# Attention tile pipeline reworked: head masks moved from the transposed keys to the transposed queries, key transpose hoisted one tile ahead, state update and tile prefetch reordered

A Trainium2 kernel in raw Bass, reviewed for correctness before it was run.

## The reference

~~~python
import numpy as np
import jax
import jax.numpy as jnp
def _softmax(x, axis=-1):
    return jax.nn.softmax(x, axis=axis)
def _gelu(x):
    return jax.nn.gelu(x, approximate=True)
def _silu(x):
    return jax.nn.silu(x)
def _sigmoid(x):
    return jax.nn.sigmoid(x)
def _layernorm(x, axis=-1, eps=1e-05):
    m = jnp.mean(x, axis=axis, keepdims=True)
    v = jnp.var(x, axis=axis, keepdims=True)
    return (x - m) / jnp.sqrt(v + eps)
def _scatter_add(tgt, idx, src, axis=0):
    return tgt.at[idx].add(src)
def _segment_sum(src, seg, n):
    return jax.ops.segment_sum(src, seg, n)
kernel_name = 'mk_seq_postln_d1_jaxref_r4_9938ad'
def setup_inputs(seed: int=0):
    np.random.seed(seed)
    _w = jnp.asarray
    def _L0_attn_setup():
        import jax, jax.numpy as jnp
        import numpy as np
        DIM = 256
        HEADS = 16
        HEAD_DIM = DIM // HEADS
        SCALE = float(HEAD_DIM ** (-0.25))
        ROPE_BASE = 10000.0
        def apply_rope(x):
            B, N, H, D = x.shape
            half = D // 2
            inv_freq = 1.0 / ROPE_BASE ** (jnp.arange(half, dtype=jnp.float32) / half)
            freqs = jnp.arange(N, dtype=jnp.float32)[:, None] * inv_freq[None, :]
            cos = jnp.cos(freqs)[None, :, None, :].astype(x.dtype)
            sin = jnp.sin(freqs)[None, :, None, :].astype(x.dtype)
            x1, x2 = (x[..., :half], x[..., half:])
            return jnp.concatenate([x1 * cos - x2 * sin, x1 * sin + x2 * cos], axis=-1)
        key = jax.random.key(seed)
        k1, k2, k3 = jax.random.split(key, 3)
        x = jax.random.normal(k1, (4, 1024, DIM), dtype=jnp.float32)
        w_qkv = jax.random.normal(k2, (DIM, 3 * DIM), dtype=jnp.float32) * 0.02
        w_out = jax.random.normal(k3, (DIM, DIM), dtype=jnp.float32) * 0.02
        return {'x': x, 'w_qkv': w_qkv, 'w_out': w_out}
    _L0_attn_in = _L0_attn_setup()
    def _L0_ffn_setup():
        import jax, jax.numpy as jnp
        import numpy as np
        TOP_K = 32
        TEMPERATURE = 1.0
        PARAM_SCALE = 0.02
        def _compose_weight(logits, A, B):
            vals, idx = jax.lax.top_k(logits, TOP_K)
            w = jax.nn.softmax(vals / TEMPERATURE)
            A_sel = A[idx]
            B_sel = B[idx]
            return jnp.einsum('k,kir,kro->io', w, A_sel, B_sel)
        key = jax.random.key(seed)
        ks = jax.random.split(key, 7)
        B, S, D, F, P, R = (2, 256, 256, 1024, 64, 64)
        x = jax.random.normal(ks[0], (B, S, D), dtype=jnp.float32)
        fc1_A = jax.random.normal(ks[1], (P, D, R), dtype=jnp.float32) * PARAM_SCALE
        fc1_B = jax.random.normal(ks[2], (P, R, F), dtype=jnp.float32) * PARAM_SCALE
        fc2_A = jax.random.normal(ks[3], (P, F, R), dtype=jnp.float32) * PARAM_SCALE
        fc2_B = jax.random.normal(ks[4], (P, R, D), dtype=jnp.float32) * PARAM_SCALE
        fc1_logits = jax.random.normal(ks[5], (P,), dtype=jnp.float32)
        fc2_logits = jax.random.normal(ks[6], (P,), dtype=jnp.float32)
        return {'x': x, 'fc1_A': fc1_A, 'fc1_B': fc1_B, 'fc2_A': fc2_A, 'fc2_B': fc2_B, 'fc1_logits': fc1_logits, 'fc2_logits': fc2_logits}
    _L0_ffn_in = _L0_ffn_setup()
    _d = {'L0_attn_x': _L0_attn_in['x'], 'L0_attn_w_qkv': _L0_attn_in['w_qkv'], 'L0_attn_w_out': _L0_attn_in['w_out'], 'L0_ffn_fc1_A': _L0_ffn_in['fc1_A'], 'L0_ffn_fc1_B': _L0_ffn_in['fc1_B'], 'L0_ffn_fc2_A': _L0_ffn_in['fc2_A'], 'L0_ffn_fc2_B': _L0_ffn_in['fc2_B'], 'L0_ffn_fc1_logits': _L0_ffn_in['fc1_logits'], 'L0_ffn_fc2_logits': _L0_ffn_in['fc2_logits']}
    _x0 = _d['L0_attn_x']
    _d['L0_attn_x'] = jax.random.normal(jax.random.fold_in(jax.random.key(seed), 1), (8, 1024, 256), dtype=_x0.dtype)
    del _x0
    return _d
def reference(L0_attn_x, L0_attn_w_qkv, L0_attn_w_out, L0_ffn_fc1_A, L0_ffn_fc1_B, L0_ffn_fc2_A, L0_ffn_fc2_B, L0_ffn_fc1_logits, L0_ffn_fc2_logits):
    def _L0_attn_ref(x, w_qkv, w_out):
        import jax, jax.numpy as jnp
        import numpy as np
        DIM = 256
        HEADS = 16
        HEAD_DIM = DIM // HEADS
        SCALE = float(HEAD_DIM ** (-0.25))
        ROPE_BASE = 10000.0
        def apply_rope(x):
            B, N, H, D = x.shape
            half = D // 2
            inv_freq = 1.0 / ROPE_BASE ** (jnp.arange(half, dtype=jnp.float32) / half)
            freqs = jnp.arange(N, dtype=jnp.float32)[:, None] * inv_freq[None, :]
            cos = jnp.cos(freqs)[None, :, None, :].astype(x.dtype)
            sin = jnp.sin(freqs)[None, :, None, :].astype(x.dtype)
            x1, x2 = (x[..., :half], x[..., half:])
            return jnp.concatenate([x1 * cos - x2 * sin, x1 * sin + x2 * cos], axis=-1)
        B, N, D = x.shape
        qkv = x @ w_qkv
        q, k, v = jnp.split(qkv, 3, axis=-1)
        q = q.reshape(B, N, HEADS, HEAD_DIM)
        k = k.reshape(B, N, HEADS, HEAD_DIM)
        v = v.reshape(B, N, HEADS, HEAD_DIM)
        q = apply_rope(q)
        k = apply_rope(k)
        q = jax.nn.elu(q * SCALE) + 1.0
        k = jax.nn.elu(k * SCALE) + 1.0
        qT = jnp.moveaxis(q, 1, 0)
        kT = jnp.moveaxis(k, 1, 0)
        vT = jnp.moveaxis(v, 1, 0)
        kv0 = jnp.zeros((B, HEADS, HEAD_DIM, HEAD_DIM), dtype=q.dtype)
        ks0 = jnp.zeros((B, HEADS, HEAD_DIM), dtype=q.dtype)
        def step(carry, qkv_t):
            kv, ks = carry
            qt, kt, vt = qkv_t
            kv = kv + jnp.einsum('bhd,bhm->bhdm', kt, vt)
            ks = ks + kt
            denom = jnp.maximum(jnp.einsum('bhd,bhd->bh', qt, ks), 1e-06)
            out_t = jnp.einsum('bhd,bhdm->bhm', qt, kv) / denom[..., None]
            return ((kv, ks), out_t)
        _, outT = jax.lax.scan(step, (kv0, ks0), (qT, kT, vT))
        out = jnp.moveaxis(outT, 0, 1).reshape(B, N, D)
        return out @ w_out
    def _L0_ffn_ref(x, fc1_A, fc1_B, fc2_A, fc2_B, fc1_logits, fc2_logits):
        import jax, jax.numpy as jnp
        import numpy as np
        TOP_K = 32
        TEMPERATURE = 1.0
        PARAM_SCALE = 0.02
        def _compose_weight(logits, A, B):
            vals, idx = jax.lax.top_k(logits, TOP_K)
            w = jax.nn.softmax(vals / TEMPERATURE)
            A_sel = A[idx]
            B_sel = B[idx]
            return jnp.einsum('k,kir,kro->io', w, A_sel, B_sel)
        W1 = _compose_weight(fc1_logits, fc1_A, fc1_B)
        W2 = _compose_weight(fc2_logits, fc2_A, fc2_B)
        h = jax.nn.gelu(jnp.einsum('bsd,df->bsf', x, W1))
        return jnp.einsum('bsf,fd->bsd', h, W2)
    x = L0_attn_x
    x = _layernorm(x + _L0_attn_ref(x, L0_attn_w_qkv, L0_attn_w_out), axis=-1)
    x = _layernorm(x + _L0_ffn_ref(x, L0_ffn_fc1_A, L0_ffn_fc1_B, L0_ffn_fc2_A, L0_ffn_fc2_B, L0_ffn_fc1_logits, L0_ffn_fc2_logits), axis=-1)
    return x
_drawn_inputs = setup_inputs
def setup_inputs(seed=0):
    import zlib
    import numpy as np
    out = dict(_drawn_inputs(seed))
    spreads = {}
    factors = {'L0_attn_w_qkv': 6.397,
     'L0_attn_w_out': 6.432,
     'L0_ffn_fc1_A': 8.0,
     'L0_ffn_fc1_B': 8.0,
     'L0_ffn_fc2_A': 8.0,
     'L0_ffn_fc2_B': 8.0,
     'L0_ffn_fc1_logits': 8.0,
     'L0_ffn_fc2_logits': 8.0}
    for name, (base, spread) in spreads.items():
        noise = np.random.default_rng([zlib.crc32(name.encode()), seed]).standard_normal(out[name].shape)
        drawn = base * np.exp(spread * noise) if base else spread * noise
        out[name] = jnp.asarray(drawn.astype(out[name].dtype))
    for name, factor in factors.items():
        out[name] = (out[name] * factor).astype(out[name].dtype)
    return out
~~~

## The kernel before

This version passed the check below.

Parts that the change does not touch are left out, as marked.

~~~python
from contextlib import ExitStack
import concourse.bass as bass
from concourse import mybir
F32 = mybir.dt.float32
F32R = mybir.dt.float32r
U32 = mybir.dt.uint32
ALU = mybir.AluOpType
ACT = mybir.ActivationFunctionType
AX = mybir.AxisListType
P = 128
BATCH, SEQ, DIM = 8, 1024, 256
HEADS, HD = 16, 16
HALF = 64
TILES = BATCH * SEQ // P
TILES_PER_SEQ = SEQ // P
KT = DIM // P
FFN = 1024
PRIMS, TOPK, RANK = 64, 32, 64
PAIRS = TOPK // 2
SLOTS = 4
ROUNDS = PAIRS // SLOTS
GROUP = 4
GROUPS = TILES // GROUP
FB = FFN // P
RING = 4
SPLITS = 2
LN_EPS = 1e-5
DEN_MIN = 1e-6
NEG = -3.0e38
CONSTS = dict(tri=P, tri_rest=P, score_mask=HALF, head_mask=P, ident=P, even=1, odd=1)
def const_columns():
    at, out = 0, {}
    for name, n in CONSTS.items():
        out[name] = (at, at + n)
        at += n
    return out, at
def build_program(nc, xT, x, w_qkv, w_out, consts, rope_table, logits, factors, out):
    with ExitStack() as ctx:
        def sb(name, shape, dt=F32):
            return ctx.enter_context(nc.sbuf_tensor(name, shape, dt))
        def sem(name):
            return ctx.enter_context(nc.semaphore(name))
        psum = ctx.enter_context(nc.psum_tensor("psum", [P, 8, 512], F32))
# ... lines 44 to 46 left out
        const_sb = sb("const_sb", [P, ncols])
        def const(name):
            return const_sb[:, cols[name][0]:cols[name][1]]
        wqkv_hl = sb("wqkv_hl", [P, 2, KT, 3 * DIM], F32R)
# ... lines 51 to 61 left out
        xT_in = sb("xT_in", [P, 2, DIM])
        rope_tab = sb("rope_tab", [P, TILES_PER_SEQ, 2 * HD])
        scratch = sb("scratch", [P, 5, 2 * DIM])
        rope_cos, rope_sin, roped, feat_exp, feat_relu = (scratch[:, i] for i in range(5))
        feat = sb("feat", [P, 2, 2 * DIM])
        v_pad = sb("v_pad", [P, 2, HEADS, 2 * HD])
        den_prod = sb("den_prod", [P, DIM])
        den = sb("den", [P, HEADS])
        den_max = sb("den_max", [P, HEADS])
        den_inv = sb("den_inv", [P, HEADS])
        q_norm = sb("q_norm", [P, DIM])
        qT = sb("qT", [P, KT, P])
        kT = sb("kT", [P, 2, KT, P])
        state_sb = sb("state_sb", [P, 2, KT, P])
        scores_sb = sb("scores_sb", [P, 4, 4, HALF])
        oT = sb("oT", [P, KT, P])
        fence_out = sb("fence_out", [P, 1])
        stats1 = sb("stats1", [P, TILES, 6])
        mean1 = sb("mean1", [P, TILES])
        moment_sum, moment_dif, moment_m2, moment_var, moment_sq = (
            scratch[:, 4, i * TILES:(i + 1) * TILES] for i in range(5))
        var1 = sb("var1", [P, TILES])
        exponent = sb("exponent", [P, TILES])
        rstd1 = sb("rstd1", [P, TILES])
        slot = sb("slot", [P, SLOTS, DIM + FFN])
# ... lines 87 to 107 left out
        b_v = b_o[:, DIM:2 * DIM]
        b_scores = psum[:, 4:8, :]
        b_kT, b_qT = bank[6][:, 0:DIM], bank[7][:, 0:DIM]
        def flat(a):
            return a.rearrange("p a d -> p (a d)")
        s_logits, s_const, s_rope, s_wout = (sem(n) for n in (
            "logits_loaded", "const_loaded", "rope_loaded", "wout_loaded"))
        s_wqkv = [sem(f"wqkv_loaded{k}") for k in range(KT)]
        s_xin = [sem("xin_loaded0"), sem("xin_loaded1")]
        s_res = [sem("residual_loaded0"), sem("residual_loaded1")]
        s_slot = [sem(f"slot_loaded{s}") for s in range(SLOTS)]
        (topk_step, topk_done, top_exp_done, top_w_done, bcast_ready, factor_w_ready, zeroed, w_high, w_low) = (
            sem(n) for n in ("topk_step", "topk_done", "top_exp_done", "top_w_done", "bcast_ready",
                             "factor_w_ready", "zeroed", "w_high", "w_low"))
        (x_high, x_low, qk_ready, v_ready, qk_used, v_used, roped_ready, exp_done, relu_done, feat_ready,
         carry_ready, ksum_ready, ksum_used, den_done, den_max_done, den_inv_done, qnorm_ready,
         state_ready, mid_ready, acc_done, own_done, kT_psum, qT_psum, kT_ready, qT_ready, scores_ready,
         scores_masked, o_ready, o_high, o_used, o_low, y_ready, y_used, stats1_ready) = (sem(n) for n in (
             "x_high", "x_low", "qk_ready", "v_ready", "qk_used", "v_used", "roped_ready", "exp_done", "relu_done",
             "feat_ready", "carry_ready", "ksum_ready", "ksum_used", "den_done", "den_max_done", "den_inv_done",
             "qnorm_ready", "state_ready", "mid_ready", "acc_done", "own_done", "kT_psum", "qT_psum",
             "kT_ready", "qT_ready", "scores_ready", "scores_masked", "o_ready", "o_high", "o_used", "o_low",
             "y_ready", "y_used", "stats1_ready"))
        (factor_high, factor_low, pair_summed, moment_step, w1_high, w1_low, w2_high, w2_low, var1_ready,
         rstd1_ready) = (sem(n) for n in (
             "factor_high", "factor_low", "pair_summed", "moment_step", "w1_high", "w1_low",
             "w2_high", "w2_low", "var1_ready", "rstd1_ready"))
        (x1_ready, x1_copied, x1T_psum, x1T_high, x1T_low, h_psum, h_act, h_low, y2_psum, y2_added,
         stats2_ready, var2_ready, rstd2_ready, result_ready, stored) = (sem(n) for n in (
             "x1_ready", "x1_copied", "x1T_psum", "x1T_high", "x1T_low", "h_psum", "h_act",
             "h_low", "y2_psum", "y2_added", "stats2_ready", "var2_ready", "rstd2_ready", "result_ready",
             "stored"))
        block = ctx.enter_context(nc.Block())
        def tile_loop(engine, step):
            step(0, 0, 1)
            with engine.Fori(1, TILES // 2 - 1) as i:
                step(2 * i - 1, 1, i)
                step(2 * i, 0, i + 1)
            for t in range(TILES - 3, TILES):
                step(t, t % 2, t // 2 + 1)
        def at(t, least):
            return t >= least if isinstance(t, int) else least <= 1
        def before(t, end):
            return t < end if isinstance(t, int) else True
        def group_loop(engine, step):
            step(0, True, True)
            with engine.Fori(1, GROUPS - 2) as g:
                step(g, True, True)
            step(GROUPS - 2, True, False)
            step(GROUPS - 1, False, False)
        def starts_late(g):
            return not isinstance(g, int) or g > 0
        @block.sync
        def _(sp):
            tokens = x.rearrange("(t p) d -> t p d", p=P)
            def load_tile(t, p):
                sp.dma_start(xT_in[:, p, :], xT[bass.ds(t, 1)].rearrange("a p c -> (a p) c")).then_inc(s_xin[p], 16)
                sp.dma_start(flat(stream[:, bass.ds(t, 1), :]), tokens[bass.ds(t, 1)].rearrange("a p c -> (a p) c"))\
                    .then_inc(s_res[p], 16)
            sp.dma_start(logit_sb[:], logits).then_inc(s_logits, 16)
            qkv_rows = w_qkv.rearrange("(k p) n -> p k n", p=P)
            for k in range(KT):
                sp.dma_start(raw_qkv[:, k * 3 * DIM:(k + 1) * 3 * DIM], qkv_rows[:, k, :]).then_inc(s_wqkv[k], 16)
                load_tile(k, k)
            sp.dma_start(const_sb[:], consts).then_inc(s_const, 16)
            sp.dma_start(rope_tab[:], rope_table).then_inc(s_rope, 16)
            sp.dma_start(raw_out.rearrange("p (k n) -> p k n", k=KT), w_out.rearrange("(k p) n -> p k n", p=P))\
                .then_inc(s_wout, 16)
            def gather(fc, n, s, first):
                if not first:
                    sp.wait_ge(factor_low, fc * PAIRS + n - SLOTS + 1)
                for half in range(2):
                    k = sp.value_load(top_idx[fc:fc + 1, bass.ds(2 * n + half, 1)], min_val=0, max_val=PRIMS - 1)
                    sp.dma_start(slot[half * RANK:(half + 1) * RANK, s, :],
                                 factors[fc][bass.ds(k, 1)].rearrange("a r c -> (a r) c")).then_inc(s_slot[s], 16)
            sp.wait_ge(topk_done, 1)
            sp.wait_ge(w_low, KT + 1)
            for s in range(SLOTS):
                gather(0, s, s, True)
            def next_tile(t, p):
                sp.wait_ge(x_low, t - 1)
                load_tile(t, p)
            with sp.Fori(1, TILES // 2) as i:
                next_tile(2 * i, 0)
                next_tile(2 * i + 1, 1)
            with sp.Fori(1, ROUNDS) as r:
                for s in range(SLOTS):
                    gather(0, r * SLOTS + s, s, False)
            for s in range(SLOTS):
                gather(1, s, s, False)
            def copy_x1(g):
                sp.wait_ge(x1_ready, (g + 1) * GROUP)
                if starts_late(g):
                    sp.wait_ge(x1T_psum, 2 * g)
                sp.dma_start(x1_group, stream[:, bass.ds(g * GROUP, GROUP), :]).then_inc(x1_copied, 16)
            copy_x1(0)
            with sp.Fori(1, ROUNDS) as r:
                for s in range(SLOTS):
                    gather(1, r * SLOTS + s, s, False)
            result_out = out.rearrange("(g t p) d -> g p t d", t=GROUP, p=P)
            def group_step(g, has_next, has_third):
                if has_next:
                    copy_x1(g + 1)
                sp.wait_ge(result_ready, g + 1)
                sp.dma_start(result_out[bass.ds(g, 1)].rearrange("a p t d -> p (a t) d"),
                             stream[:, bass.ds(g * GROUP, GROUP), :]).then_inc(stored, 16)
            group_loop(sp, group_step)
            sp.wait_ge(stored, 16 * GROUPS)
        @block.gpsimd
        def _(pool):
            def rope_sum(n):
                pool.wait_ge(qk_used, n + 1)
                if at(n, 1):
                    pool.wait_ge(relu_done, n)
                nc.gpsimd.tensor_tensor(roped, rope_cos, rope_sin, ALU.add).then_inc(roped_ready, 1)
            def split_x(n, p):
                pool.wait_ge(x_high, n + 1)
                nc.gpsimd.tensor_tensor(xT_low[:, p], xT_in[:, p], xT_high[:, p].bitcast(F32),
                                        ALU.subtract).then_inc(x_low, 1)
            def split_o(n):
                pool.wait_ge(o_used, n + 1)
                if at(n, 1):
                    pool.wait_ge(y_ready, n)
                nc.gpsimd.tensor_tensor(oT_low, oT[:], oT_high.bitcast(F32), ALU.subtract).then_inc(o_low, 1)
            def step(t, parity, number):
                if before(t, TILES - 1):
                    rope_sum(t + 1)
# ... lines 235 to 248 left out
            nc.gpsimd.tensor_tensor(rstd1[:], var1[:], exponent[:], ALU.pow).then_inc(rstd1_ready, 1)
            with pool.Fori(0, GROUPS) as g:
                pool.wait_ge(var2_ready, g + 1)
                nc.gpsimd.tensor_tensor(rstd2[:], var2[:], exponent[:, 0:GROUP], ALU.pow).then_inc(rstd2_ready, 1)
        @block.scalar
        def _(act):
            copy = nc.scalar.activation
            def split_x(n, p, loads):
                act.wait_ge(s_xin[p], 16 * loads)
                if not (isinstance(n, int) and n < 2):
                    act.wait_ge(v_ready, n - 1)
                copy(xT_high[:, p], xT_in[:, p], ACT.Copy).then_inc(x_high, 1)
            def move_v(n, p):
                act.wait_ge(v_ready, n + 1)
                if isinstance(n, int) and n < 2:
                    act.wait_ge(zeroed, 2)
                dst = v_pad[:, p].rearrange("k (a b) c -> k a (b c)", b=2)
                dst = dst.rearrange("k a (b c) -> k a b c", c=HD)[:, :, 0:4:3, :]
                copy(dst, b_v.rearrange("k (a b c) -> k a b c", b=2, c=HD), ACT.Copy).then_inc(v_used, 1)
            def features(n):
                act.wait_ge(roped_ready, n + 1)
                if at(n, 1):
                    act.wait_ge(feat_ready, n)
                copy(feat_exp, roped, ACT.Exp).then_inc(exp_done, 1)
                copy(feat_relu, roped, ACT.Relu).then_inc(relu_done, 1)
            def move_o(n):
                act.wait_ge(o_ready, n + 1)
                if at(n, 1):
                    act.wait_ge(y_ready, n)
                o = b_o[:, 0:DIM].rearrange("p (k n) -> p k n", k=KT)
                copy(oT_high, o, ACT.Copy).then_inc(o_high, 1)
                copy(oT[:], o, ACT.Copy).then_inc(o_used, 1)
            def step(t, parity, number):
                if at(t, 1):
                    move_o(t - 1)
                act.wait_ge(kT_psum, t + 1)
                k = b_kT.rearrange("p (k n) -> p k n", k=KT)
                copy(kT[:, 0], k, ACT.Copy, scale=const("even")).then_inc(kT_ready, 1)
                copy(kT[:, 1], k, ACT.Copy, scale=const("odd")).then_inc(kT_ready, 1)
                if before(t, TILES - 1):
                    features(t + 1)
                    move_v(t + 1, 1 - parity)
                act.wait_ge(qT_psum, t + 1)
                copy(qT[:], b_qT.rearrange("p (k n) -> p k n", k=KT), ACT.Copy).then_inc(qT_ready, 1)
                if before(t, TILES - 3):
                    split_x(t + 3, 1 - parity, number + 2 if parity == 1 else number + 1)
            split_x(0, 0, 1)
            for k in range(KT):
                act.wait_ge(s_wqkv[k], 16)
                copy(wqkv_hl[:, 0, k, :], raw_qkv[:, k * 3 * DIM:(k + 1) * 3 * DIM], ACT.Copy).then_inc(w_high, 1)
            split_x(1, 1, 1)
            act.wait_ge(s_wout, 16)
            copy(wout_hl[:, 0].rearrange("p k n -> p (k n)"), raw_out, ACT.Copy).then_inc(w_high, 1)
            act.wait_ge(s_const, 16)
            act.wait_ge(topk_done, 1)
            nc.scalar.activation(top_exp[:], top_val[:], ACT.Exp, bias=neg_max[:, 0:1],
                                 accum_out=top_sum[:]).then_inc(top_exp_done, 1)
            features(0)
            move_v(0, 0)
            split_x(2, 0, 2)
            tile_loop(act, step)
            def move_x1T(g, first_bank):
                for k in range(KT):
                    act.wait_ge(x1T_psum, 2 * g + k + 1)
                    copy(x1T_hl[:, 0, k, :], bank[first_bank + k], ACT.Copy).then_inc(x1T_high, 1)
            def split_factors(fc, n, s):
                act.wait_ge(s_slot[s], 32 * (fc * ROUNDS + n + 1))
                pair = fc * PAIRS + n * SLOTS + s
                if not (isinstance(n, int) and fc == 0 and n == 0 and s < SPLITS):
                    act.wait_ge(pair_summed, pair - SPLITS + 1)
                copy(factor_hl[:, 0, s % SPLITS, DIM:], slot[:, s, DIM:], ACT.Copy)
                copy(factor_hl[:, 0, s % SPLITS, 0:DIM], slot[:, s, 0:DIM], ACT.Copy,
                     scale=factor_w[:, fc, bass.ds(n * SLOTS + s, 1)]).then_inc(factor_high, 1)
            act.wait_ge(factor_w_ready, 1)
            for s in range(SLOTS):
                split_factors(0, 0, s)
                if s == SPLITS - 1:
                    move_o(TILES - 1)
            with act.Fori(1, ROUNDS) as n:
                for s in range(SLOTS):
                    split_factors(0, n, s)
            for s in range(SLOTS):
                split_factors(1, 0, s)
                if s == 0:
                    act.wait_ge(pair_summed, PAIRS)
                copy(w1_hl[:, 0, s // 2, s % 2 * 512:(s % 2 + 1) * 512], bank[s], ACT.Copy).then_inc(w1_high, 1)
            move_x1T(0, 0)
            with act.Fori(1, ROUNDS) as n:
                for s in range(SLOTS):
                    split_factors(1, n, s)
            act.wait_ge(pair_summed, 2 * PAIRS)
            for k in range(2):
                copy(w2_hl[:, 0, 4 * k:4 * k + 4, :].rearrange("p (c f) n -> p c (f n)", c=2),
                     psum[:, 4 + 2 * k:6 + 2 * k, :], ACT.Copy).then_inc(w2_high, 1)
            def group_step(g, has_next, has_third):
                for f in range(FB):
                    act.wait_ge(h_psum, g * FB + f + 1)
                    if f == 0 and starts_late(g):
                        act.wait_ge(y2_psum, g * GROUP)
                    copy(hT_hl[:, 0, f, :], bank[f % RING], ACT.Gelu_apprx_tanh)
                    if f >= 2 or starts_late(g):
                        act.wait_ge(h_low, g * FB + f - 1)
                    copy(gelu_out[:, f % 2], bank[f % RING], ACT.Gelu_apprx_tanh).then_inc(h_act, 1)
                if has_next:
                    move_x1T(g + 1, 4)
            group_loop(act, group_step)
        @block.vector
        def _(dve):
# ... lines 357 to 367 left out
            for r in range(TOPK // 8):
# ... lines 369 to 371 left out
                if r < TOPK // 8 - 1:
                    chained(nc.vector.match_replace(logit_sb[:], top_val[:, eight], logit_sb[:], NEG))
            nc.vector.tensor_scalar(neg_max[:], top_val[:, 0:1], -1.0, None, ALU.mult).then_inc(topk_done, 1)
            for k in range(KT):
                dve.wait_ge(w_high, k + 1)
# ... lines 377 to 380 left out
            def rope(n):
                dve.wait_ge(qk_ready, n + 1)
                if at(n, 1):
                    dve.wait_ge(roped_ready, n)
                qk = b_qk.rearrange("p (h c) -> p h c", c=HD)
                position = n % TILES_PER_SEQ
                cos = rope_tab[:, bass.ds(position, 1), 0:HD].broadcast_to([P, 2 * HEADS, HD])
                nc.vector.tensor_tensor(rope_cos.rearrange("p (h c) -> p h c", c=HD), qk, cos, ALU.mult)
                half = HD // 2
                for i, (a, b) in enumerate(((0, half), (half, 0))):
                    sin = rope_tab[:, bass.ds(position, 1), HD + a:HD + a + half].broadcast_to([P, 2 * HEADS, half])
                    last = nc.vector.tensor_tensor(rope_sin.rearrange("p (h c) -> p h c", c=HD)[:, :, a:a + half],
                                                   qk[:, :, b:b + half], sin, ALU.mult)
                last.then_inc(qk_used, 1)
            def finish_features(n, p):
                dve.wait_ge(exp_done, n + 1)
                dve.wait_ge(relu_done, n + 1)
                nc.vector.scalar_tensor_tensor(out=feat[:, p, :], in0=feat_exp, scalar=1.0, in1=feat_relu,
                                               op0=ALU.min, op1=ALU.add).then_inc(feat_ready, 1)
            def mask_state(which):
                return nc.vector.tensor_tensor(
                    state_sb[:, which], b_state.rearrange("p (k n) -> p k n", k=KT),
                    const("head_mask").unsqueeze(1).broadcast_to([P, KT, P]), ALU.mult)
            def carry(t, new_sequence):
                if at(t, 1):
                    dve.wait_ge(state_ready, 2 * t)
                if new_sequence is True:
                    nc.vector.memset(b_acc, 0.0).then_inc(topk_step, 1)
                    dve.wait_ge(topk_step, steps[0] + 1)
                elif new_sequence is not None:
                    with dve.If_eq(dve.to_reg(new_sequence % (TILES_PER_SEQ // 2)), 0):
                        nc.vector.memset(b_acc, 0.0)
                        nc.vector.drain()
                mask_state(0).then_inc(carry_ready, 1)
            def fence(semaphore, value):
                dve.wait_ge(semaphore, value)
                nc.vector.tensor_copy(fence_out[:], const("even"))
            def moments(stats, n, base, mean, var, signal):
                v = nc.vector
                v.tensor_tensor(moment_sum[:, 0:n], stats[:, :, 1], stats[:, :, 4], ALU.add)
                v.tensor_tensor(moment_dif[:, 0:n], stats[:, :, 1], stats[:, :, 4], ALU.subtract)
                v.tensor_tensor(moment_m2[:, 0:n], stats[:, :, 2], stats[:, :, 5], ALU.add).then_inc(moment_step, 1)
                dve.wait_ge(moment_step, base + 1)
                v.tensor_scalar(mean[:], moment_sum[:, 0:n], 0.5, None, ALU.mult)
                v.tensor_tensor(moment_sq[:, 0:n], moment_dif[:, 0:n], moment_dif[:, 0:n], ALU.mult)
                v.tensor_scalar(moment_var[:, 0:n], moment_m2[:, 0:n], 1.0 / DIM, LN_EPS, ALU.mult, ALU.add)\
# ... lines 427 to 430 left out
            def layer_norm1(n, p, loads):
# ... lines 432 to 436 left out
                nc.vector.bn_stats(flat(stats1[:, bass.ds(n, 1), :]), row).then_inc(stats1_ready, 1)
            def step(t, parity, number):
                if isinstance(t, int):
                    carry(t, True if t == 0 else None)
                else:
                    carry(t, number - 1 if parity == 0 else None)
                dve.wait_ge(ksum_ready, t + 1)
                nc.vector.tensor_tensor(den_prod[:], feat[:, parity, 0:DIM], b_ksum, ALU.mult).then_inc(ksum_used, 1)
                dve.wait_ge(ksum_used, t + 1)
                nc.vector.tensor_reduce(den[:], den_prod[:].rearrange("p (h c) -> p h c", c=HD), AX.X, ALU.add)\
                    .then_inc(den_done, 1)
                dve.wait_ge(den_done, t + 1)
                nc.vector.tensor_scalar(den_max[:], den[:], DEN_MIN, None, ALU.max).then_inc(den_max_done, 1)
                dve.wait_ge(den_max_done, t + 1)
                nc.vector.reciprocal(den_inv[:], den_max[:]).then_inc(den_inv_done, 1)
                dve.wait_ge(den_inv_done, t + 1)
                nc.vector.tensor_tensor(q_norm[:].rearrange("p (h c) -> p h c", c=HD),
                                        feat[:, parity, 0:DIM].rearrange("p (h c) -> p h c", c=HD),
                                        den_inv[:].unsqueeze(2).broadcast_to([P, HEADS, HD]), ALU.mult).then_inc(qnorm_ready, 1)
                if before(t, TILES - 1):
                    finish_features(t + 1, 1 - parity)
                if at(t, 1):
                    layer_norm1(t - 1, 1 - parity, number if parity == 1 else number - 1)
                dve.wait_ge(state_ready, 2 * t + 1)
                mask_state(1).then_inc(mid_ready, 1)
                for part in range(2):
                    dve.wait_ge(scores_ready, 2 * t + part + 1)
                    tiles = slice(2 * part, 2 * part + 2)
                    nc.vector.tensor_tensor(
# ... lines 466 to 565 left out
        def _(pe):
            mm = nc.tensor.matmul
            def split_product(to, left, right, start=True, first=True, last=True):
                terms = ((0, 0), (0, 1), (1, 0))
                for i, (a, b) in enumerate(terms):
                    product = mm(to, left[a], right[b], start=start and first and i == 0,
                                 stop=(last and i == 2) or not start, skip_group_check=not start)
                return product
            def project_qk(n, p, ks=range(KT)):
                pe.wait_ge(x_high, n + 1)
                pe.wait_ge(x_low, n + 1)
                if at(n, 1):
                    pe.wait_ge(qk_used, n)
                for k in ks:
# ... lines 580 to 584 left out
            def project_v(n, p):
                if at(n, 1):
                    pe.wait_ge(v_used, n)
                    if not (isinstance(n, int) and n == 1):
                        pe.wait_ge(o_used, n - 1)
                for k in range(KT):
                    last = split_product(b_v, (xT_high[:, p, k * P:(k + 1) * P], xT_low[:, p, k * P:(k + 1) * P]),
                                         (wqkv_hl[:, 0, k, 2 * DIM:], wqkv_hl[:, 1, k, 2 * DIM:]),
                                         first=(k == 0), last=(k == KT - 1))
                last.then_inc(v_ready, 1)
            def output_projection(t):
                pe.wait_ge(o_high, t + 1)
                pe.wait_ge(o_low, t + 1)
                if at(t, 1):
                    pe.wait_ge(y_used, t)
                for k in range(KT):
                    last = split_product(b_y[:, 0:DIM], (oT_high[:, k, :], oT_low[:, k, :]),
                                         (wout_hl[:, 0, k, :], wout_hl[:, 1, k, :]), first=(k == 0), last=(k == KT - 1))
                last.then_inc(y_ready, 1)
            def add_to_state(half, parity, before_last=None):
                rows = slice(half * HALF, (half + 1) * HALF)
                values = v_pad[rows, parity].rearrange("k (a b) c -> k a (b c)", b=2)
                values = values.rearrange("k a (b c) -> k a b c", c=HD)[:, :, 0:4:3, :]
                for k in range(KT):
                    if k == KT - 1 and before_last is not None:
                        before_last()
                    last = mm(b_state[:, k * P:(k + 1) * P], feat[rows, parity, DIM + k * P:DIM + (k + 1) * P],
                              values[:, 4 * k:4 * k + 4], start=False, stop=True, skip_group_check=True)
                last.then_inc(state_ready, 1)
            def transpose(to, src):
                for k in range(KT):
                    last = nc.tensor.transpose(to[:, k * P:(k + 1) * P], src[:, k * P:(k + 1) * P], const("ident"))
                return last
            def step(t, parity, number):
                pe.wait_ge(feat_ready, t + 1)
                pe.wait_ge(carry_ready, t + 1)
                mm(b_ksum, const("tri"), feat[:, parity, DIM:2 * DIM], start=False, stop=True,
                   skip_group_check=True).then_inc(ksum_ready, 1)
                transpose(b_kT, feat[:, parity, DIM:2 * DIM]).then_inc(kT_psum, 1)
                if before(t, TILES - 1):
                    project_v(t + 1, 1 - parity)
                pe.wait_ge(ksum_used, t + 1)
                pe.wait_ge(v_used, t + 1)
                add_to_state(0, parity)
                if at(t, 1):
                    output_projection(t - 1)
                pe.wait_ge(qnorm_ready, t + 1)
                transpose(b_qT, q_norm).then_inc(qT_psum, 1)
                if before(t, TILES - 2):
                    project_qk(t + 2, parity, (0,))
                pe.wait_ge(kT_ready, 2 * t + 2)
                pe.wait_ge(qT_ready, t + 1)
                for part in range(2):
                    for h in range(4):
                        for half in range(2):
                            span = slice(half * HALF, (half + 1) * HALF)
                            for r in (2 * part, 2 * part + 1):
                                rows = slice(32 * r, 32 * r + 32)
                                last = mm(b_scores[span, r, h * HALF:(h + 1) * HALF],
                                          kT[rows, h % 2, h // 2, span], qT[rows, h // 2, span], start=True, stop=True)
                    last.then_inc(scores_ready, 1)
                    if part == 0 and before(t, TILES - 2):
                        project_qk(t + 2, parity, (1,))
                pe.wait_ge(mid_ready, t + 1)
                mm(b_ksum, const("tri_rest"), feat[:, parity, DIM:2 * DIM], start=False, stop=True,
                   skip_group_check=True).then_inc(acc_done, 1)
                if before(t, TILES - 1):
                    pe.wait_ge(v_used, t + 2)
                elif at(t, 1):
                    pe.wait_ge(o_used, t)
                for k in range(KT):
                    for half in range(2):
                        if half == 1:
                            pe.wait_ge(scores_masked, 2 * t + k + 1)
                        mm(b_o[:, k * P + half * HALF:k * P + (half + 1) * HALF], state_sb[:, half, k, :],
                           qT[:, k, half * HALF:(half + 1) * HALF], start=(half == 0 and k == 0), stop=False,
                           skip_group_check=True)
                def own_keys(half):
                    span = slice(half * HALF, (half + 1) * HALF)
                    for h in range(4):
                        for r in range(4):
                            column = h // 2 * P + half * HALF
                            last = mm(b_o[32 * r:32 * r + 32, column:column + HALF],
                                      v_pad[span, parity, h // 2 * 8 + 2 * r + h % 2, :], scores_sb[span, r, h, :],
                                      start=False, stop=True, skip_group_check=True)
                    return last
                own_keys(0).then_inc(own_done, 1)
                add_to_state(1, parity, lambda: pe.wait_ge(own_done, t + 1))
                own_keys(1).then_inc(o_ready, 1)
            pe.wait_ge(w_high, KT)
            pe.wait_ge(w_low, KT)
            project_qk(0, 0)
            project_v(0, 0)
            pe.wait_ge(s_const, 16)
            pe.wait_ge(top_w_done, 1)
            for fc in range(2):
                for half in range(2):
                    last = mm(b_y[half * RANK:(half + 1) * RANK, DIM + fc * PAIRS:DIM + (fc + 1) * PAIRS],
                              const("tri")[0:2, RANK:2 * RANK], top_w[:, fc, half:TOPK:2], start=True, stop=True)
            last.then_inc(bcast_ready, 1)
            project_qk(1, 1)
            pe.wait_ge(factor_w_ready, 1)
            pe.wait_ge(w_low, KT + 1)
            tile_loop(pe, step)
            output_projection(TILES - 1)
            def add_pair(fc, n, s, first):
                pe.wait_ge(factor_low, fc * PAIRS + n * SLOTS + s + 1)
                part = [factor_hl[:, i, s % SPLITS] for i in range(2)]
                if fc == 0:
                    products = [(bank[2 * m + c], slice(m * P, (m + 1) * P), slice(DIM + c * 512, DIM + (c + 1) * 512),
                                 first) for m in range(KT) for c in range(2)]
                else:
                    products = [(bank[4 + f // 2][:, (f % 2) * DIM:(f % 2 + 1) * DIM],
                                 slice(DIM + f * P, DIM + (f + 1) * P), slice(0, DIM), first and f % 2 == 0)
                                for f in range(FB)]
                for to, left, right, start in products:
                    for i, (a, b) in enumerate(((0, 0), (0, 1), (1, 0))):
                        last = mm(to, part[a][:, left], part[b][:, right], start=start and i == 0, stop=True,
                                  skip_group_check=True)
                last.then_inc(pair_summed, 1)
            def transpose_x1(g, first_bank):
                pe.wait_ge(x1_copied, 16 * (g + 1))
                for k in range(KT):
                    for j in range(GROUP):
                        last = nc.tensor.transpose(bank[first_bank + k][:, j * P:(j + 1) * P],
                                                   x1_group[:, j, k * P:(k + 1) * P], const("ident"))
                    last.then_inc(x1T_psum, 1)
            pe.wait_ge(qk_used, TILES)
            pe.wait_ge(o_used, TILES)
            for s in range(SLOTS):
                if s == 0:
                    pe.wait_ge(y_used, TILES)
                add_pair(0, 0, s, s == 0)
            with pe.Fori(1, ROUNDS) as n:
                for s in range(SLOTS):
                    add_pair(0, n, s, False)
# ... lines 721 to 723 left out
            transpose_x1(0, 0)
            with pe.Fori(1, ROUNDS) as n:
                for s in range(SLOTS):
                    add_pair(1, n, s, False)
            def group_step(g, has_next, has_third):
                pe.wait_ge(x1T_low, 2 * g + 2)
                if not starts_late(g):
                    pe.wait_ge(w1_low, SLOTS)
                for f in range(FB):
# ... lines 733 to 773 left out
def kernel(L0_attn_x, L0_attn_w_qkv, L0_attn_w_out, L0_ffn_fc1_A, L0_ffn_fc1_B, L0_ffn_fc2_A, L0_ffn_fc2_B,
# ... lines 775 to 795 left out
    ap = {n: nc.dram_tensor(n, a.shape, mybir.dt.from_np(a.dtype), kind="ExternalInput").ap() for n, a in arrays.items()}
    out = nc.dram_tensor("out", (TILES * P, DIM), F32, kind="ExternalOutput").ap()
# ... lines 798 to 802 left out
~~~

## The change

The change shortens the tensor engine's path through each attention tile. Head masking moves to the query side (`qT_heads`), so one score matmul covers two heads with 128 output columns. The key transpose of the next tile is issued at the end of the current tile, and the second state update runs before the within-tile products, so the next carry can start at `own_done`. Loads of tiles 2 and 3 are issued before the top-k wait so that the pipeline fills sooner.

~~~diff
--- before.py
+++ after.py
@@ -70,9 +70,10 @@
         den_max = sb("den_max", [P, HEADS])
         den_inv = sb("den_inv", [P, HEADS])
         q_norm = sb("q_norm", [P, DIM])
         qT = sb("qT", [P, KT, P])
-        kT = sb("kT", [P, 2, KT, P])
+        qT_heads = sb("qT_heads", [P, KT, 2, P])
+        kT = sb("kT", [P, KT, P])
         state_sb = sb("state_sb", [P, 2, KT, P])
         scores_sb = sb("scores_sb", [P, 4, 4, HALF])
         oT = sb("oT", [P, KT, P])
         fence_out = sb("fence_out", [P, 1])
@@ -120,13 +121,13 @@
             sem(n) for n in ("topk_step", "topk_done", "top_exp_done", "top_w_done", "bcast_ready",
                              "factor_w_ready", "zeroed", "w_high", "w_low"))
         (x_high, x_low, qk_ready, v_ready, qk_used, v_used, roped_ready, exp_done, relu_done, feat_ready,
          carry_ready, ksum_ready, ksum_used, den_done, den_max_done, den_inv_done, qnorm_ready,
-         state_ready, mid_ready, acc_done, own_done, kT_psum, qT_psum, kT_ready, qT_ready, scores_ready,
+         state_ready, mid_ready, own_done, kT_psum, qT_psum, kT_ready, qT_ready, scores_ready,
          scores_masked, o_ready, o_high, o_used, o_low, y_ready, y_used, stats1_ready) = (sem(n) for n in (
              "x_high", "x_low", "qk_ready", "v_ready", "qk_used", "v_used", "roped_ready", "exp_done", "relu_done",
              "feat_ready", "carry_ready", "ksum_ready", "ksum_used", "den_done", "den_max_done", "den_inv_done",
-             "qnorm_ready", "state_ready", "mid_ready", "acc_done", "own_done", "kT_psum", "qT_psum",
+             "qnorm_ready", "state_ready", "mid_ready", "own_done", "kT_psum", "qT_psum",
              "kT_ready", "qT_ready", "scores_ready", "scores_masked", "o_ready", "o_high", "o_used", "o_low",
              "y_ready", "y_used", "stats1_ready"))
         (factor_high, factor_low, pair_summed, moment_step, w1_high, w1_low, w2_high, w2_low, var1_ready,
          rstd1_ready) = (sem(n) for n in (
@@ -179,16 +180,18 @@
                 for half in range(2):
                     k = sp.value_load(top_idx[fc:fc + 1, bass.ds(2 * n + half, 1)], min_val=0, max_val=PRIMS - 1)
                     sp.dma_start(slot[half * RANK:(half + 1) * RANK, s, :],
                                  factors[fc][bass.ds(k, 1)].rearrange("a r c -> (a r) c")).then_inc(s_slot[s], 16)
+            def next_tile(t, p):
+                sp.wait_ge(x_low, t - 1)
+                load_tile(t, p)
+            next_tile(2, 0)
+            next_tile(3, 1)
             sp.wait_ge(topk_done, 1)
             sp.wait_ge(w_low, KT + 1)
             for s in range(SLOTS):
                 gather(0, s, s, True)
-            def next_tile(t, p):
-                sp.wait_ge(x_low, t - 1)
-                load_tile(t, p)
-            with sp.Fori(1, TILES // 2) as i:
+            with sp.Fori(2, TILES // 2) as i:
                 next_tile(2 * i, 0)
                 next_tile(2 * i + 1, 1)
             with sp.Fori(1, ROUNDS) as r:
                 for s in range(SLOTS):
@@ -278,19 +281,20 @@
                 o = b_o[:, 0:DIM].rearrange("p (k n) -> p k n", k=KT)
                 copy(oT_high, o, ACT.Copy).then_inc(o_high, 1)
                 copy(oT[:], o, ACT.Copy).then_inc(o_used, 1)
             def step(t, parity, number):
+                act.wait_ge(kT_psum, t + 1)
+                copy(kT[:], b_kT.rearrange("p (k n) -> p k n", k=KT), ACT.Copy).then_inc(kT_ready, 1)
                 if at(t, 1):
                     move_o(t - 1)
-                act.wait_ge(kT_psum, t + 1)
-                k = b_kT.rearrange("p (k n) -> p k n", k=KT)
-                copy(kT[:, 0], k, ACT.Copy, scale=const("even")).then_inc(kT_ready, 1)
-                copy(kT[:, 1], k, ACT.Copy, scale=const("odd")).then_inc(kT_ready, 1)
                 if before(t, TILES - 1):
                     features(t + 1)
                     move_v(t + 1, 1 - parity)
                 act.wait_ge(qT_psum, t + 1)
-                copy(qT[:], b_qT.rearrange("p (k n) -> p k n", k=KT), ACT.Copy).then_inc(qT_ready, 1)
+                q = b_qT.rearrange("p (k n) -> p k n", k=KT)
+                copy(qT_heads[:, :, 0, :], q, ACT.Copy, scale=const("even")).then_inc(qT_ready, 1)
+                copy(qT_heads[:, :, 1, :], q, ACT.Copy, scale=const("odd")).then_inc(qT_ready, 1)
+                copy(qT[:], q, ACT.Copy).then_inc(qT_ready, 1)
                 if before(t, TILES - 3):
                     split_x(t + 3, 1 - parity, number + 2 if parity == 1 else number + 1)
             split_x(0, 0, 1)
             for k in range(KT):
@@ -401,17 +405,18 @@
                 return nc.vector.tensor_tensor(
                     state_sb[:, which], b_state.rearrange("p (k n) -> p k n", k=KT),
                     const("head_mask").unsqueeze(1).broadcast_to([P, KT, P]), ALU.mult)
             def carry(t, new_sequence):
-                if at(t, 1):
-                    dve.wait_ge(state_ready, 2 * t)
                 if new_sequence is True:
                     nc.vector.memset(b_acc, 0.0).then_inc(topk_step, 1)
                     dve.wait_ge(topk_step, steps[0] + 1)
                 elif new_sequence is not None:
                     with dve.If_eq(dve.to_reg(new_sequence % (TILES_PER_SEQ // 2)), 0):
+                        dve.wait_ge(own_done, t)
                         nc.vector.memset(b_acc, 0.0)
                         nc.vector.drain()
+                if at(t, 1):
+                    dve.wait_ge(own_done, t)
                 mask_state(0).then_inc(carry_ready, 1)
             def fence(semaphore, value):
                 dve.wait_ge(semaphore, value)
                 nc.vector.tensor_copy(fence_out[:], const("even"))
@@ -600,28 +605,28 @@
                 for k in range(KT):
                     last = split_product(b_y[:, 0:DIM], (oT_high[:, k, :], oT_low[:, k, :]),
                                          (wout_hl[:, 0, k, :], wout_hl[:, 1, k, :]), first=(k == 0), last=(k == KT - 1))
                 last.then_inc(y_ready, 1)
-            def add_to_state(half, parity, before_last=None):
+            def add_to_state(half, parity):
                 rows = slice(half * HALF, (half + 1) * HALF)
                 values = v_pad[rows, parity].rearrange("k (a b) c -> k a (b c)", b=2)
                 values = values.rearrange("k a (b c) -> k a b c", c=HD)[:, :, 0:4:3, :]
                 for k in range(KT):
-                    if k == KT - 1 and before_last is not None:
-                        before_last()
                     last = mm(b_state[:, k * P:(k + 1) * P], feat[rows, parity, DIM + k * P:DIM + (k + 1) * P],
                               values[:, 4 * k:4 * k + 4], start=False, stop=True, skip_group_check=True)
                 last.then_inc(state_ready, 1)
             def transpose(to, src):
                 for k in range(KT):
                     last = nc.tensor.transpose(to[:, k * P:(k + 1) * P], src[:, k * P:(k + 1) * P], const("ident"))
                 return last
+            def transpose_k(n, p):
+                pe.wait_ge(feat_ready, n + 1)
+                transpose(b_kT, feat[:, p, DIM:2 * DIM]).then_inc(kT_psum, 1)
             def step(t, parity, number):
                 pe.wait_ge(feat_ready, t + 1)
                 pe.wait_ge(carry_ready, t + 1)
                 mm(b_ksum, const("tri"), feat[:, parity, DIM:2 * DIM], start=False, stop=True,
                    skip_group_check=True).then_inc(ksum_ready, 1)
-                transpose(b_kT, feat[:, parity, DIM:2 * DIM]).then_inc(kT_psum, 1)
                 if before(t, TILES - 1):
                     project_v(t + 1, 1 - parity)
                 pe.wait_ge(ksum_used, t + 1)
                 pe.wait_ge(v_used, t + 1)
@@ -630,25 +635,25 @@
                     output_projection(t - 1)
                 pe.wait_ge(qnorm_ready, t + 1)
                 transpose(b_qT, q_norm).then_inc(qT_psum, 1)
                 if before(t, TILES - 2):
-                    project_qk(t + 2, parity, (0,))
-                pe.wait_ge(kT_ready, 2 * t + 2)
-                pe.wait_ge(qT_ready, t + 1)
+                    project_qk(t + 2, parity)
+                pe.wait_ge(kT_ready, t + 1)
+                pe.wait_ge(qT_ready, 3 * t + 2)
                 for part in range(2):
-                    for h in range(4):
+                    for k in range(KT):
                         for half in range(2):
                             span = slice(half * HALF, (half + 1) * HALF)
                             for r in (2 * part, 2 * part + 1):
                                 rows = slice(32 * r, 32 * r + 32)
-                                last = mm(b_scores[span, r, h * HALF:(h + 1) * HALF],
-                                          kT[rows, h % 2, h // 2, span], qT[rows, h // 2, span], start=True, stop=True)
+                                last = mm(b_scores[span, r, k * P:(k + 1) * P], kT[rows, k, span],
+                                          qT_heads[rows, k, :, span], start=True, stop=True)
                     last.then_inc(scores_ready, 1)
-                    if part == 0 and before(t, TILES - 2):
-                        project_qk(t + 2, parity, (1,))
                 pe.wait_ge(mid_ready, t + 1)
                 mm(b_ksum, const("tri_rest"), feat[:, parity, DIM:2 * DIM], start=False, stop=True,
-                   skip_group_check=True).then_inc(acc_done, 1)
+                   skip_group_check=True)
+                add_to_state(1, parity)
+                pe.wait_ge(qT_ready, 3 * t + 3)
                 if before(t, TILES - 1):
                     pe.wait_ge(v_used, t + 2)
                 elif at(t, 1):
                     pe.wait_ge(o_used, t)
@@ -668,9 +673,11 @@
                                       v_pad[span, parity, h // 2 * 8 + 2 * r + h % 2, :], scores_sb[span, r, h, :],
                                       start=False, stop=True, skip_group_check=True)
                     return last
                 own_keys(0).then_inc(own_done, 1)
-                add_to_state(1, parity, lambda: pe.wait_ge(own_done, t + 1))
+                if before(t, TILES - 1):
+                    transpose_k(t + 1, 1 - parity)
+                pe.wait_ge(own_done, t + 1)
                 own_keys(1).then_inc(o_ready, 1)
             pe.wait_ge(w_high, KT)
             pe.wait_ge(w_low, KT)
             project_qk(0, 0)
@@ -684,8 +691,9 @@
             last.then_inc(bcast_ready, 1)
             project_qk(1, 1)
             pe.wait_ge(factor_w_ready, 1)
             pe.wait_ge(w_low, KT + 1)
+            transpose_k(0, 0)
             tile_loop(pe, step)
             output_projection(TILES - 1)
             def add_pair(fc, n, s, first):
                 pe.wait_ge(factor_low, fc * PAIRS + n * SLOTS + s + 1)
~~~

## The check

The check is the build for the chip, then a run in the instruction-level simulator with its race detector on. The run must end, and the outputs must be finite and agree with the reference within bounds. The ways it can end:

A. it passes
B. a data race: two accesses to the same memory (SBUF, PSUM or DRAM) that nothing orders, a PSUM bank conflict among them
C. a semaphore race: a wait that different increments can meet, or an increment or clear that is not ordered with a wait and can change what the wait sees
D. deadlock or hang: instructions wait on each other for ever, whether the build finds the cycle, the simulator stops, or the run times out
E. NaN or inf turns up in an output or on the way
F. wrong values: finite, but they differ from the reference by more than the check allows
G. a read of memory that was never written or still holds another tile's data, or an access out of bounds
H. the build refuses the kernel: no space, an operand or instruction that the hardware rules do not allow, or a check of the builder such as low-precision accumulation
I. the chip stops the program with an error

## The review, before the run

**Queries: bank 7, the place that deserves least trust.** The layout says `b_scores = psum[:, 4:8, :]` and `b_qT` is `bank[7][:, 0:DIM]`. Score tile r = 3 therefore lands in bank 7. Its columns `k * P:(k + 1) * P`, for k = 0 and 1, are exactly columns 0 to 255, the bytes of `b_qT`.

ScalarE now reads `b_qT` three times per tile: the even copy, the odd copy, then `copy(qT[:], q, ACT.Copy)`. Each increments `qT_ready`, so tile t ends at 3t+3. Before the scores the PE waits only for `pe.wait_ge(qT_ready, 3 * t + 2)`, which covers the first two copies.

The score loop then contains no wait. Part 0 writes banks 4 and 5, and part 1 writes banks 6 and 7. The wait for 3t+3 comes only after the scores, the `tri_rest` product and `add_to_state(1, parity)`.

For t = 0, the PE passes at `qT_ready` = 2 and may issue the r = 3 matmuls while the third copy is still reading bank 7. Eight part-0 matmuls stand in between, but that is elapsed time and not an order. `mid_ready` is waited on only after part 1, and it comes from VectorE. Nothing orders ScalarE's read before the PE's write, to the same bytes and the same bank, in every tile.

The old code had one `qT` copy and waited for it (`t + 1`) before any score, so it was safe.

**Keys: bank 6.** `transpose_k(t + 1)` writes bank 6 after the PE has waited for `scores_masked` 2t+2, so VectorE has finished reading the old scores. Part 1 of the next tile writes bank 6 after `kT_ready` t+2, and the single key copy is finished by then. `kT` in SBUF is overwritten only after `kT_psum`, which follows the previous tile's score matmuls in PE order. Safe.

**`qT`, `qT_heads`.** Both are rewritten after `qT_psum` of the next tile, which follows all PE reads of the current one. The `qT` read by the state product is covered by 3t+3. Safe.

**State bank.** `carry` now waits for `own_done` ≥ t. In PE order, `tri_rest`, `add_to_state(1)` and the `state_sb` products of tile t-1 all precede `own_keys(0)`. The memset and `mask_state(0)` therefore see a finished state, and `state_sb[:, 0]` is free. The PE writes the accumulator bank again only after `carry_ready`. `state_ready` still counts 2t+1 and 2t+2.

**`b_o` and values.** The waits on `v_used` t+2 or `o_used` t remain before the state products. `own_keys(1)` still waits for `own_done`. Safe.

**`feat`.** `finish_features` rewrites a buffer two tiles later, after a `ksum_ready` that follows every PE reader. Safe.

**Deadlock.** `transpose_k(t + 1)` needs `feat_ready` t+2. VectorE gives that before `mid_ready` t+1, which the PE has already passed. ScalarE's step t waits for `kT_psum` t+1, issued in PE step t-1, and then `o_ready` t, with no dependence back. The prologue `transpose_k(0, 0)` needs only the features of tile 0. No cycle found.

**Sync queue.** Tiles 2 and 3 wait for `x_low` 1 and 2, and the loop starts at 2, so 64 tiles are loaded once each. The early loads touch `stream` and `xT_in`. The `w_low` wait still guards the gathers into `slot`. The definition of `raw_qkv` is not shown; the placement of that wait suggests that it shares `slot`.

**Indices and numerics.** Column k·128 + e·64 equals the old h·64 with h = 2k + e. Masking q by `even`/`odd` instead of k gives the same dot product. The two-dimensional output with a three-dimensional moving operand has a precedent in `add_to_state`. SBUF grows by 1 KiB per partition. No visible line waits on the removed `acc_done`.

If part 0 takes longer than the third copy, the values could still come out right; a race detector does not accept that.

Chances: A 5%, B 87%, C 1%, D 1%, E 0.5%, F 2%, G 1%, H 2%, I 0.5%.

Forecast: B

## The result

The version failed with a data race.

~~~text
PsumBankConflict: PSUM bank conflict (core 0): PE WRITE(psum) and the earlier Activation READ(psum) both use PSUM bank 7, partitions 0-31, and nothing orders them: the earlier instruction is Activation instruction #17 and engine PE is only synchronized with Activation instructions through #16. Two engines may not access one 2048-byte PSUM bank within the same 32-partition quadrant at the same time, reads included and whether or not their bytes overlap (here partitions 0-127 on Activation and 0-63 on PE): the bank is one single-ported RAM per partition and the hardware does not arbitrate. On trn2 the NEFF runs to completion and NRT reports TRAINIUM_NC_ERROR_TYPE_PSUM_COLLISION (NRT_EXEC_COMPLETED_WITH_ERR, code 1004), a colliding read can return corrupted data and a colliding Activation or DVE write is mostly dropped; measured for every pairing of a PE write, an Activation read or write and a DVE read or write in one block, clean across quadrants and across banks. Order the two with a semaphore wait, or put them on different banks. (neuron-cc's scheduler fences such pairs, in a pass concourse does not run; Tile serializes the accesses to each PSUM bank.)
Prior Instruction I-894 : ACT Activation out=[dt.float32@qT_set:[[256, 128], [1, 256]]] in=[dt.float32@psum_set+3584:[[4096, 128], [1, 256]], 0, 1, 0] func=ActivationFunctionType.Copy  update:S[qT_ready]++1
Current Instruction I-2330 :  PE Matmult out=[dt.float32@psum_set+3584:[[4096, 64], [1, 128]]] in=[dt.float32@qT_heads_set+49152:[[512, 32], [128, 2], [1, 64]], dt.float32@kT_set+24576:[[256, 32], [1, 64]]] start_tensor_calc=True stop_tensor_calc=True tile_size=(32, 64) tile_position=(96, 0) 
~~~

## The repair

A later version passed the same check. Against the failing version:

~~~diff
--- before.py
+++ after.py
@@ -608,57 +608,58 @@
                 last.then_inc(y_ready, 1)
             def add_to_state(half, parity):
                 rows = slice(half * HALF, (half + 1) * HALF)
                 values = v_pad[rows, parity].rearrange("k (a b) c -> k a (b c)", b=2)
                 values = values.rearrange("k a (b c) -> k a b c", c=HD)[:, :, 0:4:3, :]
                 for k in range(KT):
                     last = mm(b_state[:, k * P:(k + 1) * P], feat[rows, parity, DIM + k * P:DIM + (k + 1) * P],
                               values[:, 4 * k:4 * k + 4], start=False, stop=True, skip_group_check=True)
                 last.then_inc(state_ready, 1)
-            def transpose(to, src):
+            def transpose(to, src, before_last=None):
                 for k in range(KT):
+                    if k == KT - 1 and before_last is not None:
+                        before_last()
                     last = nc.tensor.transpose(to[:, k * P:(k + 1) * P], src[:, k * P:(k + 1) * P], const("ident"))
                 return last
-            def transpose_k(n, p):
+            def transpose_k(n, p, before_last=None):
                 pe.wait_ge(feat_ready, n + 1)
-                transpose(b_kT, feat[:, p, DIM:2 * DIM]).then_inc(kT_psum, 1)
+                transpose(b_kT, feat[:, p, DIM:2 * DIM], before_last).then_inc(kT_psum, 1)
             def step(t, parity, number):
                 pe.wait_ge(feat_ready, t + 1)
                 pe.wait_ge(carry_ready, t + 1)
                 mm(b_ksum, const("tri"), feat[:, parity, DIM:2 * DIM], start=False, stop=True,
                    skip_group_check=True).then_inc(ksum_ready, 1)
                 if before(t, TILES - 1):
                     project_v(t + 1, 1 - parity)
                 pe.wait_ge(ksum_used, t + 1)
                 pe.wait_ge(v_used, t + 1)
                 add_to_state(0, parity)
                 if at(t, 1):
                     output_projection(t - 1)
                 pe.wait_ge(qnorm_ready, t + 1)
                 transpose(b_qT, q_norm).then_inc(qT_psum, 1)
                 if before(t, TILES - 2):
                     project_qk(t + 2, parity)
                 pe.wait_ge(kT_ready, t + 1)
-                pe.wait_ge(qT_ready, 3 * t + 2)
+                pe.wait_ge(qT_ready, 3 * t + 3)
                 for part in range(2):
                     for k in range(KT):
                         for half in range(2):
                             span = slice(half * HALF, (half + 1) * HALF)
                             for r in (2 * part, 2 * part + 1):
                                 rows = slice(32 * r, 32 * r + 32)
                                 last = mm(b_scores[span, r, k * P:(k + 1) * P], kT[rows, k, span],
                                           qT_heads[rows, k, :, span], start=True, stop=True)
                     last.then_inc(scores_ready, 1)
                 pe.wait_ge(mid_ready, t + 1)
                 mm(b_ksum, const("tri_rest"), feat[:, parity, DIM:2 * DIM], start=False, stop=True,
                    skip_group_check=True)
                 add_to_state(1, parity)
-                pe.wait_ge(qT_ready, 3 * t + 3)
                 if before(t, TILES - 1):
                     pe.wait_ge(v_used, t + 2)
                 elif at(t, 1):
                     pe.wait_ge(o_used, t)
                 for k in range(KT):
                     for half in range(2):
                         if half == 1:
                             pe.wait_ge(scores_masked, 2 * t + k + 1)
                         mm(b_o[:, k * P + half * HALF:k * P + (half + 1) * HALF], state_sb[:, half, k, :],
@@ -669,20 +670,21 @@
                     for h in range(4):
                         for r in range(4):
                             column = h // 2 * P + half * HALF
                             last = mm(b_o[32 * r:32 * r + 32, column:column + HALF],
                                       v_pad[span, parity, h // 2 * 8 + 2 * r + h % 2, :], scores_sb[span, r, h, :],
                                       start=False, stop=True, skip_group_check=True)
                     return last
                 own_keys(0).then_inc(own_done, 1)
                 if before(t, TILES - 1):
-                    transpose_k(t + 1, 1 - parity)
-                pe.wait_ge(own_done, t + 1)
+                    transpose_k(t + 1, 1 - parity, lambda: pe.wait_ge(own_done, t + 1))
+                else:
+                    pe.wait_ge(own_done, t + 1)
                 own_keys(1).then_inc(o_ready, 1)
             pe.wait_ge(w_high, KT)
             pe.wait_ge(w_low, KT)
             project_qk(0, 0)
             project_v(0, 0)
             pe.wait_ge(s_const, 16)
             pe.wait_ge(top_w_done, 1)
             for fc in range(2):
                 for half in range(2):
~~~

## Which parts matter

Each of these was run through the same check:

- only the part of the repair at lines 617 to 623 (from `def transpose(to, src):`) of the failing version: failed with a data race, as before
- only the part of the repair at lines 641 to 641 (from `pe.wait_ge(qT_ready, 3 * t + 2)`) of the failing version: passed the check
- only the part of the repair at lines 655 to 655 (from `pe.wait_ge(qT_ready, 3 * t + 3)`) of the failing version: failed with a data race, as before

## Why

**Cause.** Two lines of the failing version do not fit together. ScalarE now reads `b_qT` with three copies per tile. The third is `copy(qT[:], q, ACT.Copy).then_inc(qT_ready, 1)`. The PE starts the score matmuls after `pe.wait_ge(qT_ready, 3 * t + 2)`, which the second copy already satisfies.

That count fits the SBUF operand: the even and odd copies fill `qT_heads`, which the scores read. It does not cover PSUM. `b_qT` is `bank[7][:, 0:DIM]`, and `b_scores = psum[:, 4:8, :]` places score tile r = 3 in bank 7, columns 0 to 255. The third copy can still be reading those bytes when the PE writes them.

**From the lines to the message.** Bank 7 starts at element 7 × 512 = 3584, the `psum_set+3584` in both instructions. The PE instruction has tile position (96, 0) and writes 64 partitions by 128 columns. It is therefore r = 3, half = 0, k = 0, the second matmul of part 1. Its operands agree: 96 × 512 = 49152 in `qT_heads` and 96 × 256 = 24576 in `kT`.

On the ScalarE side, counting the activations in program order from one gives ten before the tile loop:
- `split_x(0)`, two weight copies, `split_x(1)` and the `wout` copy are 1 to 5;
- the top-k exponential is 6;
- `features(0)` is 7 and 8, `move_v(0)` is 9, and `split_x(2)` is 10.

Step t = 0 adds the key copy (11), `features(1)` (12 and 13), `move_v(1)` (14), and the three query copies (15, 16, 17). So #17 is the `qT` copy of tile 0, and #16 is the odd-head copy. The tool says that the PE is synchronized through #16. That is what a wait for `3 * 0 + 2` gives.

The later `pe.wait_ge(qT_ready, 3 * t + 3)` stands after all the scores. It protects the state product's read of `qT` in SBUF and comes too late for bank 7. `mid_ready` also comes after the scores, and VectorE raises it.

**Repair.** The line that cures the fault is `pe.wait_ge(qT_ready, 3 * t + 3)` placed before the scores. Applied alone (line 641), it passed the check. All three copies of tile t have then completed before the PE writes any score, so this is a real order. It gives up the overlap of the third copy with the first score matmuls.

Removing the later wait (line 655) does not help: alone it failed as before. Once line 641 is raised, the later wait is redundant, and deleting it is cleanup.

The `before_last` hook at lines 617 to 623 failed alone as before. With its default of `None` it changes nothing. The edit at the end of `step` uses the hook to move the `own_done` wait inside the key transpose. That edit was not run alone; since line 641 passes without it, this race does not need it.

**Not settled.** The failing run stopped at the race, so it does not show whether its values would have been wrong, or how close in time the copy and the matmul came.

## On a chip

It can do harm: the Trainium skill's PSUM page says that a TensorE write and a ScalarE read of one bank and quadrant at the same time are not arbitrated, raise `PSUM_COLLISION` (status 1004), and mostly give the reader wrong data. Even without a simultaneous access, the code lets the PE overwrite query bytes before the third copy has read them. Whether the two really meet on a chip depends on timing that no run above shows.

## The review in hindsight

The review was right, in letter and in cause. The deciding step was to turn both views into bank numbers, with `b_qT` in `bank[7]` and r = 3 of `psum[:, 4:8, :]` in the same bank, and then to count which of the three copies `3 * t + 2` covers.

It also kept elapsed time apart from order: "Eight part-0 matmuls stand in between, but that is elapsed time and not an order." It checked that the later waits, `3 * t + 3` and `mid_ready`, come after the scores. The tool names the same pair, the `qT` copy and an r = 3 matmul in bank 7.

The places it called safe hold as far as the check goes, since the version with only line 641 changed passed.

## What to carry to other kernels

When one PSUM read becomes several, recount every wait on their semaphore. A wait that covers the copies producing an operand may not cover the last copy out of the bank that the next matmul overwrites. List each view of a bank by bank number, and check that the writer waits for every earlier reader of that bank on another engine, the last copy included; instructions that merely stand in between are not an order. A later wait with the full count protects only what comes after it.
